# A change to a kernel

A Trainium2 kernel in Tile for eight cores.

## The inputs

From the reference program:

~~~python
kernel_name = 'mk_adj_resnorm_d4_adj_r2_f2ff0d'
~~~

The reference program's inputs, by name, type and shape, before any split over the cores:

~~~text
x: bfloat16 [8, 1024, 128]
adj: bfloat16 [1024, 1024]
L0_gnn_Wg0: bfloat16 [128, 128]
L0_gnn_bg0: bfloat16 [128]
L0_gnn_Wg1: bfloat16 [128, 128]
L0_gnn_bg1: bfloat16 [128]
L0_gnn_Wih: bfloat16 [4, 512, 128]
L0_gnn_Whh: bfloat16 [4, 512, 128]
L0_gnn_bih: bfloat16 [4, 512]
L0_gnn_bhh: bfloat16 [4, 512]
L1_gnn_w1_loop: bfloat16 [128, 128]
L1_gnn_w1_neigh: bfloat16 [128, 128]
L1_gnn_b1: bfloat16 [128]
L1_gnn_w2_loop: bfloat16 [128, 128]
L1_gnn_w2_neigh: bfloat16 [128, 128]
L1_gnn_b2: bfloat16 [128]
L2_gnn_W1: bfloat16 [256, 128]
L2_gnn_b1: bfloat16 [256]
L2_gnn_g1: bfloat16 [256]
L2_gnn_be1: bfloat16 [256]
L2_gnn_W2: bfloat16 [128, 256]
L2_gnn_b2: bfloat16 [128]
L2_gnn_g2: bfloat16 [128]
L2_gnn_be2: bfloat16 [128]
L3_gnn_W: bfloat16 [128, 128]
L3_gnn_a: bfloat16 [256, 1]
~~~

## The kernel

This version passes the check below. Parts that the changes do not touch are left out, as marked.

~~~python
import numpy as np
from concourse import bass, mybir
from concourse.masks import make_identity
from concourse.replica_groups import CoreAddress, get_dma_mask_from_physical, logical_to_physical_core_id
BF = mybir.dt.bfloat16
F32 = mybir.dt.float32
AF = mybir.ActivationFunctionType
OP = mybir.AluOpType
AX = mybir.AxisListType
ET = mybir.EngineType
RG = [list(range(8))]
EPS = 1e-5
FAST_LIMIT = 28.0
IF_ENGINES = [ET.PE, ET.Activation, ET.DVE]
def input_shard_spec():
    return {"x": (("core_a", "core_b", "hbm"), None, None)}
def kernel(tc, ins, outs):
    nc = tc.nc
    out = outs[0]
    V, S, G, T = nc.vector, nc.scalar, nc.gpsimd, nc.tensor
    def mm(o, l, r, start, stop):
        T.matmul(o, lhsT=l, rhs=r, start=start, stop=stop, skip_group_check=True)
    with tc.sbuf_pool(name="const", bufs=1) as cp, tc.sbuf_pool(name="work", bufs=2) as wp, tc.manual_schedule(engines={ET.PE, ET.Activation, ET.DVE}):
        banks = [tc.psum_pool(name="ps", bufs=8)]
        pools = [banks[0].__enter__()]
        def swap_pool(name, bufs):
            if banks[0] is not None:
                banks[0].__exit__(None, None, None)
            banks[0] = tc.psum_pool(name=name, bufs=bufs) if bufs else None
            pools[0] = banks[0].__enter__() if bufs else None
        def ps(shape, dtype=F32):
            return pools[0].tile(shape, dtype, tag="b", name="bank")
        def pair():
            return [ps([128, 4, 128]), ps([128, 4, 128])]
        ident = cp.tile([128, 128], BF, name="ident")
        make_identity(nc, ident[:])
        vrow = cp.tile([10, 128], BF, name="vrow")
        G.dma_start(out=vrow[0:1, :], in_=ins["L1_gnn_b1"].rearrange("(o h) -> o h", o=1))
        G.dma_start(out=vrow[1:2, :], in_=ins["L1_gnn_b2"].rearrange("(o h) -> o h", o=1))
        G.dma_start(out=vrow[2:4, :], in_=ins["L2_gnn_g1"].rearrange("(o h) -> o h", o=2))
        G.dma_start(out=vrow[4:6, :], in_=ins["L2_gnn_be1"].rearrange("(o h) -> o h", o=2))
        G.dma_start(out=vrow[6:7, :], in_=ins["L2_gnn_g2"].rearrange("(o h) -> o h", o=1))
        G.dma_start(out=vrow[7:8, :], in_=ins["L2_gnn_be2"].rearrange("(o h) -> o h", o=1))
        G.dma_start(out=vrow[8:10, :], in_=ins["L3_gnn_a"].rearrange("(o h) z -> o (h z)", o=2))
        x_tok = cp.tile([128, 8, 128], BF, name="x_tok")
        nc.sync.dma_start(out=x_tok[:], in_=ins["x"][0].rearrange("(p k) d -> p k d", k=8))
        wg0 = cp.tile([128, 128], BF, name="wg0")
        S.dma_start(out=wg0[:], in_=ins["L0_gnn_Wg0"][:, :])
        bgr = cp.tile([1, 1, 128], BF, name="bgr")
        S.dma_start(out=bgr[:, 0, :], in_=ins["L0_gnn_bg0"][:].rearrange("(o h) -> o h", o=1))
        adj = cp.tile([128, 8, 1024], BF, name="adj")
        adj_v = ins["adj"][:, :].rearrange("(p k) s -> p k s", k=8)
        for k in range(8):
            nc.sync.dma_start(out=adj[:, k, :], in_=adj_v[:, k, :])
        bg1 = cp.tile([128, 128], BF, name="bg1")
        S.dma_start(out=bg1[:], in_=ins["L0_gnn_bg1"][:].rearrange("(o h) -> o h", o=1).broadcast_to([128, 128]))
        wg1 = cp.tile([128, 128], BF, name="wg1")
        S.dma_start(out=wg1[:], in_=ins["L0_gnn_Wg1"][:, :])
        wih = cp.tile([128, 16, 128], BF, name="wih", tag="wih")
        nc.sync.dma_start(out=wih[:], in_=ins["L0_gnn_Wih"].rearrange("p (g h) d -> h (p g) d", h=128))
        whh = cp.tile([128, 12, 128], BF, name="whh")
        nc.sync.dma_start(out=whh[:], in_=ins["L0_gnn_Whh"][1:4].rearrange("p (g h) d -> h (p g) d", h=128))
        brow = cp.tile([128, 2048], BF, name="brow", tag="brow")
# ... lines 64 to 66 left out
        w1l = cp.tile([128, 128], BF, name="w1l")
        w1n = cp.tile([128, 128], BF, name="w1n")
        w2l = cp.tile([128, 128], BF, name="w2l")
        w2n = cp.tile([128, 128], BF, name="w2n")
        w1r = cp.tile([128, 2, 128], BF, name="w1r")
        w2r = cp.tile([128, 256], BF, name="w2r")
        wx = cp.tile([128, 128], BF, name="wx")
# ... lines 74 to 83 left out
        sel1 = cp.tile([48, 4], F32, name="sel1")
        sel1_d = nc.inline_tensor(w6.reshape(48, 4))
        nc.sync.dma_start(out=sel1[:], in_=sel1_d[:, :])
        w2 = np.tile(np.diag([-1 / 8, 1 / 8]).astype(np.float32), (8, 1))
        sel2 = cp.tile([16, 2], F32, name="sel2")
        sel2_d = nc.inline_tensor(w2)
        nc.sync.dma_start(out=sel2[:], in_=sel2_d[:, :])
        negm = cp.tile([128, 128], BF, name="negm")
        V.memset(negm[:], -1.0)
        onesm = cp.tile([128, 512], BF, name="onesm")
        V.memset(onesm[:], 1.0)
        bg4 = cp.tile([128, 4, 128], BF, name="bg4")
        V.memset(bg4[:], 0.0)
        epsc = cp.tile([128, 2], F32, name="epsc")
        V.memset(epsc[:, 0:1], EPS)
        V.memset(epsc[:, 1:2], 4 * EPS)
        cent = cp.tile([128, 128], BF, name="cent")
        V.tensor_scalar(out=cent[:], in0=ident[:], scalar1=-1.0 / 128, scalar2=None, op0=OP.add)
        ident3 = cp.tile([128, 128], BF, name="ident3")
        V.tensor_scalar(out=ident3[:], in0=ident[:], scalar1=3.0, scalar2=None, op0=OP.mult)
        cent4 = cp.tile([128, 4, 128], BF, name="cent4")
        for i in range(4):
            V.tensor_copy(out=cent4[:, i, :], in_=cent[:])
        onef = cp.tile([128, 128], F32, name="onef")
        V.memset(onef[:], 1.0)
        identf = cp.tile([128, 128], F32, name="identf")
        V.tensor_copy(out=identf[:], in_=ident[:])
        def evac(dst0, src0, dst1, src1):
            V.tensor_copy(out=dst0, in_=src0)
            S.activation(out=dst1, in_=src1, func=AF.Identity)
        dinvd = cp.tile([128, 1], F32, name="dinvd")
        V.memset(dinvd[:], 1.0)
        def preload(func, t):
            S.activation(out=t[:], in_=t[:], func=func, scale=0.0)
        preload(AF.Sigmoid, dinvd)
        def warm(n):
            warm_into(ps([128, 4, 128]), n)
        def warm_into(w_ps, n):
            for i in range(n):
                mm(w_ps[:], ident[:], onesm[:].rearrange("p (a b) -> p a b", a=4), True, True)
        def transpose_half(src, h):
            t_ps = ps([128, 4, 128], BF)
            for k in range(4):
                T.transpose(out=t_ps[:, k, :], in_=src[:, 4 * h + k, :], identity=ident[:])
            return t_ps
        def transpose_tok(src, name, e0=None):
            t = wp.tile([128, 8, 128], BF, name=name, tag="tT")
            p0, p1 = transpose_half(src, 0), transpose_half(src, 1)
            evac(t[:, 0:4, :], p0[:], t[:, 4:8, :], p1[:])
            return t
        xT = cp.tile([128, 8, 128], BF, name="xT")
        w_ps = ps([128, 4, 128])
        for i in range(18):
            mm(w_ps[:, 0, :], negm[:], negm[:], True, True)
        p0, p1 = transpose_half(x_tok, 0), transpose_half(x_tok, 1)
        evac(xT[:, 0:4, :], p0[:], xT[:, 4:8, :], p1[:])
        V.tensor_copy(out=bg4[0:1], in_=bgr[:].broadcast_to([1, 4, 128]))
        def dense_mm(srcT, w, brow_ap):
            z_ps = pair()
            if brow_ap is not None:
                for c in range(2):
                    mm(z_ps[c][:], onesm[:, 0:128], brow_ap, True, False)
            for k in range(8):
                mm(z_ps[k // 4][:, k % 4, :], srcT[:, k, :], w[:], brow_ap is None and k % 4 == 0, k % 4 == 3)
            return z_ps
        def evac_pair(z_ps, name, tag):
            z = wp.tile([128, 8, 128], BF, name=name, tag=tag)
            evac(z[:, 0:4, :], z_ps[0][:], z[:, 4:8, :], z_ps[1][:])
            return z
        adjT = cp.tile([128, 8, 1024], BF, name="adjT")
        adj_s = adj[:].rearrange("p k (q s) -> p k s q", s=8)
        def adj_tr(k, on_s=False):
            a_ps = ps([128, 8, 128], BF)
            for s in range(8):
                T.transpose(out=a_ps[:, s, :], in_=adj_s[:, k, s, :], identity=ident[:])
            dst = adjT[:, :, k * 128:(k + 1) * 128]
            if not on_s:
                V.tensor_copy(out=dst, in_=a_ps[:])
            else:
                S.activation(out=dst, in_=a_ps[:], func=AF.Identity)
        def adj_part(h_ps, z, c, ss, first=None, last=None):
            for s in ss:
                mm(h_ps[c][:], z[:, s, :], adjT[:, s, c * 512:(c + 1) * 512], s == first, s == last)
        def relu_evac(h_ps, dst, bias=None):
            if bias is None:
                V.tensor_scalar(out=dst[:, 0:4, :], in0=h_ps[0][:], scalar1=0.0, scalar2=None, op0=OP.max)
                S.activation(out=dst[:, 4:8, :], in_=h_ps[1][:], func=AF.Relu)
            else:
                V.tensor_scalar(out=dst[:, 0:4, :], in0=h_ps[0][:], scalar1=bias, scalar2=0.0, op0=OP.add, op1=OP.max)
                S.activation(out=dst[:, 4:8, :], in_=h_ps[1][:], func=AF.Relu, bias=bias)
        def adj_tr_split(k):
            for i in range(2):
                a_ps = ps([128, 4, 128], BF)
                for s in range(4):
                    T.transpose(out=a_ps[:, s, :], in_=adj_s[:, k, 4 * i + s, :], identity=ident[:])
                dst = adjT[:, 4 * i:4 * i + 4, k * 128:(k + 1) * 128]
                if i == 0:
                    V.tensor_copy(out=dst, in_=a_ps[:])
                else:
                    S.activation(out=dst, in_=a_ps[:], func=AF.Identity)
        wihT = cp.tile([128, 16, 128], BF, name="wihT", tag="wihT")
        whhT = cp.tile([128, 12, 128], BF, name="whhT")
        def tr_blocks(dst, src, lo, hi):
            t_ps = ps([128, 8, 128], BF)
            for j in range(lo, hi):
                T.transpose(out=t_ps[:, j - lo, :], in_=src[:, j, :], identity=ident[:])
            return lambda: V.tensor_copy(out=dst[:, lo:hi, :], in_=t_ps[:, 0:hi - lo, :])
        adj_tr(0)
        z0_ps = dense_mm(xT, wg0, bg4[:])
# ... lines 193 to 199 left out
        h1 = wp.tile([128, 8, 128], BF, name="h1", tag="h")
# ... lines 201 to 204 left out
        adj_part(h1_ps, z0, 0, range(6, 8), None, 7)
        V.tensor_scalar(out=h1[:, 0:4, :], in0=h1_ps[0][:], scalar1=0.0, scalar2=None, op0=OP.max)
        z1 = wp.tile([128, 8, 128], BF, name="z1", tag="z")
        z1_ps = pair()
        def z1_mm(c):
            for k in range(4 * c, 4 * c + 4):
                mm(z1_ps[c][:, k % 4, :], h1[:, k, :], wg1[:], k % 4 == 0, k % 4 == 3)
            V.tensor_tensor(out=z1[:, 4 * c:4 * c + 4, :], in0=z1_ps[c][:], in1=bg1[:].unsqueeze(1).broadcast_to([128, 4, 128]), op=OP.add)
        adj_part(h1_ps, z0, 1, range(0, 5), 0)
        z1_mm(0)
        adj_part(h1_ps, z0, 1, range(5, 8), None, 7)
        S.activation(out=h1[:, 4:8, :], in_=h1_ps[1][:], func=AF.Relu)
        h2_ps = [ps([128, 8, 64]), ps([128, 8, 64])]
        adjT_pk = adjT[:].rearrange("q s (k p) -> q s k p", k=8)
        def conv2(c, ss):
            for s in ss:
                mm(h2_ps[c][:], z1[:, s, :], adjT_pk[:, s, :, 64 * c:64 * c + 64], s == 0, s == 7)
        hT = cp.tile([128, 1024], BF, name="hT")
# ... lines 223 to 226 left out
        maskT = cp.tile([128, 8, 1024], BF, name="maskT")
        def masks(ks):
            for k in ks:
                V.tensor_scalar(out=maskT[:, k, :], in0=adjT[:, k, :], scalar1=0.0, scalar2=None, op0=OP.not_equal)
        rsum = cp.tile([128, 8], F32, name="rsum")
        csum = cp.tile([128, 8], F32, name="csum")
        def pool_sum(src, dst):
            a = cp.tile([128, 8, 512], F32, name="sumA", tag="att")
            b = cp.tile([128, 8, 256], F32, name="sumB", tag="mn")
            G.tensor_tensor(out=a[:], in0=src[:, :, 0:512], in1=src[:, :, 512:1024], op=OP.add)
            cur, oth, n = a, b, 512
            while n > 1:
                n //= 2
                o = oth[:, :, 0:n] if n > 1 else dst[:].unsqueeze(2)
                G.tensor_tensor(out=o, in0=cur[:, :, 0:n], in1=cur[:, :, n:2 * n], op=OP.add)
                cur, oth = oth, cur
        pool_sum(adj, rsum)
        pool_sum(adjT, csum)
        dgt = wp.tile([128, 8, 128], F32, name="dgt", tag="f4", bufs=1)
        for k in range(8):
            G.tensor_tensor(out=dgt[:, k, :], in0=adjT[:, k, k * 128:(k + 1) * 128], in1=ident[:], op=OP.mult)
        GI, GF, GG, GO = 0, 1, 2, 3
        def windows(hf, p):
            if p == 3:
                return (0, 170) if hf == 0 else (510, 171)
            return hf * 512, 512 // p
        def xview(hf, p, s):
            base, N = windows(hf, p)
            start = base + s
            return hT[:, start:start + p * (N - 1) + 1:p], N
        def part_bias(hf, p, s, fill=0):
            N = windows(hf, p)[1]
            if p == 1:
                t = {g: ps([128, 512]) for g in (GI, GG, GO)}
                dst = {g: t[g][:] for g in t}
            else:
                t = [ps([128, 2, 256]), ps([128, 2, 256])]
                dst = {g: t[g // 2][:, g % 2, 0:N] for g in range(4) if s or g != GF}
            for i in range(fill):
                mm(t[0][:], ident[:], onesm[:].rearrange("p (a b) -> p a b", a=2), True, True)
            for g in dst:
                b = (p - 1) * 4 + g
                mm(dst[g], brow[:, b * 128:(b + 1) * 128], onesm[:, 0:N], p == 1 or g in (GI, GG), False)
            return t, dst
        def part_x(hf, p, s, xt):
            xin, N = xview(hf, p, s)
            for g in xt[1]:
                b = (p - 1) * 4 + g
                mm(xt[1][g], wihT[:, b, :], xin, False, s == 0)
            return xt
        state = {}
        class Step:
            def __init__(self, hf, p, s, xt):
                self.hf, self.p, self.s = hf, p, s
                self.t, self.dst = xt
                self.xin, self.N = xview(hf, p, s)
                self.W = 512 if p == 1 else 256
                self.sfx = ("1" if p == 1 else "") + "ab"[hf]
                self.nb = 1 if p == 1 else 2
            def tile(self, name, two=False):
                return wp.tile([128, 2, self.W] if two else [128, self.W], BF, name=name + self.sfx, bufs=self.nb)
            def part_h(self):
                if self.s > 0:
                    for g in range(4):
                        mm(self.dst[g], whhT[:, (self.p - 2) * 4 + g, :], state[self.hf][1], False, True)
            def gates(self):
                N = self.N
                self.sg, self.gg = self.tile("sg", True), self.tile("gg")
                if self.s > 0:
                    S.activation(out=self.sg[:, :, 0:N], in_=self.t[0][:, :, 0:N], func=AF.Sigmoid)
                else:
                    S.activation(out=self.sg[:, 0, 0:N], in_=self.dst[GI], func=AF.Sigmoid)
                S.activation(out=self.gg[:, 0:N], in_=self.dst[GG], func=AF.Tanh)
            def out_gate(self):
                self.so = self.tile("so")
                S.activation(out=self.so[:, 0:self.N], in_=self.dst[GO], func=AF.Sigmoid)
            def cell(self):
                N = self.N
                self.c = self.tile("c")
                if self.s == 0:
                    V.tensor_tensor(out=self.c[:, 0:N], in0=self.sg[:, 0, 0:N], in1=self.gg[:, 0:N], op=OP.mult)
                else:
                    t1, t2 = self.tile("t1"), self.tile("t2")
                    V.tensor_tensor(out=t1[:, 0:N], in0=self.sg[:, 1, 0:N], in1=state[self.hf][0], op=OP.mult)
                    V.tensor_tensor(out=t2[:, 0:N], in0=self.sg[:, 0, 0:N], in1=self.gg[:, 0:N], op=OP.mult)
                    self.t12 = t1, t2
            def cell_sum(self):
                N = self.N
                if self.s > 0:
                    V.tensor_tensor(out=self.c[:, 0:N], in0=self.t12[0][:, 0:N], in1=self.t12[1][:, 0:N], op=OP.add)
            def tanh_c(self):
                self.th = self.tile("th")
                S.activation(out=self.th[:, 0:self.N], in_=self.c[:, 0:self.N], func=AF.Tanh)
            def hidden(self):
                N = self.N
                if self.s < self.p - 1:
                    hn = self.tile("hn")
                    V.tensor_tensor(out=hn[:, 0:N], in0=self.so[:, 0:N], in1=self.th[:, 0:N], op=OP.mult)
                    state[self.hf] = (self.c[:, 0:N], hn[:, 0:N])
                else:
                    V.tensor_tensor(out=self.xin, in0=self.so[:, 0:N], in1=self.th[:, 0:N], op=OP.mult)
        steps = [(p, s) for p in (1, 2, 3, 4) for s in range(p)]
        bias, xt = {}, {}
        def pre_bias(hf, i, fill=0):
            if i < len(steps):
                bias[hf, i] = part_bias(hf, *steps[i], fill)
        def pre_x(hf, i):
            if i < len(steps):
                xt[hf, i] = part_x(hf, *steps[i], bias[hf, i])
        def tr_gates(p):
            t_ps = ps([128, 8, 128], BF)
            for j in range(4):
                T.transpose(out=t_ps[:, j, :], in_=wih[:, (p - 1) * 4 + j, :], identity=ident[:])
            for j in range(4):
                T.transpose(out=t_ps[:, 4 + j, :], in_=whh[:, (p - 2) * 4 + j, :], identity=ident[:])
            return (lambda: V.tensor_copy(out=wihT[:, (p - 1) * 4:p * 4, :], in_=t_ps[:, 0:4, :]),
                    lambda: V.tensor_copy(out=whhT[:, (p - 2) * 4:(p - 1) * 4, :], in_=t_ps[:, 4:8, :]))
# ... lines 344 to 346 left out
        S.activation(out=hT_pk[:, :, 0:64], in_=h2_ps[0][:], func=AF.Relu)
        pre_x(0, 0)
        conv2(1, range(3, 8))
        A = Step(0, 1, 0, bias[0, 0])
# ... lines 351 to 354 left out
        V.tensor_scalar(out=hT_pk[:, :, 64:128], in0=h2_ps[1][:], scalar1=0.0, scalar2=None, op0=OP.max)
# ... lines 356 to 362 left out
        vcol = cp.tile([128, 10], F32, name="vcol")
        acol = cp.tile([128, 2], BF, name="acol")
        wT = cp.tile([128, 5, 128], BF, name="wT")
        B = Step(1, 1, 0, bias[1, 0])
# ... lines 367 to 373 left out
        x3 = tr_gates(3)
        pre_x(1, 1)
        pre_bias(0, 2)
        mid, end = {1: (x3[1],)}, {1: (x3[0],)}
        for i, (p, s) in list(enumerate(steps))[1:]:
            A, B = Step(0, p, s, bias[0, i]), Step(1, p, s, bias[1, i])
# ... lines 380 to 388 left out
            pre_bias(1, i + 1)
            if not last:
                pre_x(0, i + 1)
                if s > 0:
                    pre_x(1, i + 1)
            if s > 0:
                pre_bias(0, i + 2, 2 if last else 0)
            if i == 2:
                mid[3] = tr_gates(4)
            if i == 5:
                wt_ps = ps([128, 8, 128], BF)
                for t in range(2):
                    T.transpose(out=wt_ps[:, t, :], in_=w1r[:, t, :], identity=ident[:])
                    T.transpose(out=wt_ps[:, 2 + t, :], in_=w2r[:, t * 128:(t + 1) * 128], identity=ident[:])
                T.transpose(out=wt_ps[:, 4, :], in_=wx[:], identity=ident[:])
                T.transpose(out=wt_ps[:, 5, 0:10], in_=vrow[:], identity=ident[0:10, 0:10])
                mid[6] = (lambda: V.tensor_copy(out=wT[:], in_=wt_ps[:, 0:5, :]),
                          lambda: V.tensor_copy(out=vcol[:], in_=wt_ps[:, 5, 0:10]),
                          lambda: V.tensor_copy(out=acol[:], in_=wt_ps[:, 5, 8:10]))
            B.gates()
# ... lines 409 to 419 left out
            B.tanh_c()
            B.hidden()
            if last:
                pre_x(1, i + 1)
            for f in end.get(i, ()):
                f()
        preload(AF.Sqrt, dinvd)
        v1 = pair()
        for k in range(8):
            mm(v1[k // 4][:, k % 4, :], xT[:, k, :], cent[:], k % 4 == 0, False)
        def ln_scale(v_ps, eps):
            st = wp.tile([128, 4, 6], F32, name="ln_st")
            mv = wp.tile([128, 4, 2], F32, name="ln_mv")
            sv = wp.tile([128, 4], F32, name="ln_sv")
            sq = wp.tile([128, 128], BF, name="ln_sq")
            for k in range(4):
                V.bn_stats(out=st[:, k, :], in_=v_ps[0][:, k, :])
                S.activation(out=sq[:], in_=v_ps[1][:, k, :], func=AF.Square, scale=128.0 ** -0.5, accum_out=sv[:, k:k + 1])
            for k in range(4):
                V.bn_aggr(out=mv[:, k, :], in_=st[:, k, :])
            sd = wp.tile([128, 8], F32, name="ln_sd")
            S.activation(out=sd[:, 0:4], in_=mv[:, :, 1], func=AF.Sqrt, bias=eps)
            S.activation(out=sd[:, 4:8], in_=sv[:], func=AF.Sqrt, bias=eps)
            return sd
        def ln_apply(dst, v_ps, sd, num=None):
            rs = wp.tile([128, 8], F32, name="ln_rs")
            V.reciprocal(out=rs[:, 0:4], in_=sd[:, 0:4])
            V.reciprocal(out=rs[:, 4:8], in_=sd[:, 4:8])
            if num is not None:
                V.tensor_tensor(out=rs[:], in0=num[:], in1=rs[:], op=OP.mult)
            for k in range(4):
                V.tensor_scalar(out=dst[:, k, :], in0=v_ps[0][:, k, :], scalar1=rs[:, k:k + 1], scalar2=None, op0=OP.mult)
                S.activation(out=dst[:, 4 + k, :], in_=v_ps[1][:, k, :], func=AF.Copy, scale=rs[:, 4 + k:5 + k])
        SORD = (0, 4, 1, 5, 2, 6, 3, 7)
        def residual(res, idr):
            v_ps = pair()
            for c in range(2):
                mm(v_ps[c][:], idr[:], res[:, 4 * c:4 * c + 4, :], True, False)
            return v_ps
        def add_tok(v_ps, fT, rhs=None):
            for k in range(8):
                mm(v_ps[k // 4][:, k % 4, :], fT[:, k, :], cent[:] if rhs is None else rhs[:], False, k % 4 == 3)
        add_tok(v1, hT_pk)
        x1 = cp.tile([128, 8, 128], BF, name="x1")
        rs1 = ln_scale(v1, epsc[:, 0:1])
        ln_apply(x1, v1, rs1)
        warm(8)
        ax_ps = pair()
        adj_part(ax_ps, x1, 0, SORD[0:4], 0)
        wxT = wT[:, 4, :]
        wa_ps = ps([128, 2])
        mm(wa_ps[:], wxT, acol[:], True, True)
        wc_ps = ps([128, 128])
        mm(wc_ps[:], wxT, cent[:], True, True)
        wa = cp.tile([128, 2], BF, name="wa")
        V.tensor_copy(out=wa[:], in_=wa_ps[:])
        wc = cp.tile([128, 128], BF, name="wc")
        V.tensor_copy(out=wc[:], in_=wc_ps[:])
        waf = cp.tile([128, 2], F32, name="waf")
        V.tensor_copy(out=waf[:], in_=wa[:])
        wsq = cp.tile([128, 2], F32, name="wsq")
        V.tensor_tensor(out=wsq[:], in0=waf[:], in1=waf[:], op=OP.mult)
        adj_part(ax_ps, x1, 1, SORD[0:4], 0)
        n2_ps = ps([128, 2])
        mm(n2_ps[:], onef[:], wsq[:], True, True)
        okc = cp.tile([128, 4], F32, name="okc")
        V.tensor_reduce(out=okc[:, 0:1], in_=n2_ps[:], axis=AX.X, op=OP.max)
        V.tensor_scalar(out=okc[:, 0:1], in0=okc[:, 0:1], scalar1=FAST_LIMIT, scalar2=None, op0=OP.is_lt)
        wab = cp.tile([128, 3, 128], BF, name="wab")
        for i in range(2):
            V.tensor_scalar(out=wab[:, i, :], in0=onesm[:, 0:128], scalar1=waf[:, i:i + 1], scalar2=None, op0=OP.mult)
        V.tensor_scalar(out=wab[:, 2, :], in0=onesm[:, 0:128], scalar1=waf[:, 0:1], scalar2=0.2, op0=OP.mult, op1=OP.mult)
        bad = cp.tile([1, 1], mybir.dt.int32, name="bad")
        V.tensor_scalar(out=bad[:], in0=okc[0:1, 0:1], scalar1=-1.0, scalar2=1.0, op0=OP.mult, op1=OP.add)
        for i, f in ((1, 0.8), (2, -0.8), (3, 0.2)):
            V.tensor_scalar(out=okc[:, i:i + 1], in0=okc[:, 0:1], scalar1=f, scalar2=None, op0=OP.mult)
        adj_part(ax_ps, x1, 0, SORD[4:8], None, SORD[7])
        axT = wp.tile([128, 8, 128], BF, name="axT", tag="h")
        V.tensor_copy(out=axT[:, 0:4, :], in_=ax_ps[0][:])
        x1T = wp.tile([128, 8, 128], BF, name="x1T", tag="tT")
        p0, p1 = transpose_half(x1, 0), transpose_half(x1, 1)
        S.activation(out=x1T[:, 0:4, :], in_=p0[:], func=AF.Identity)
        V.tensor_copy(out=x1T[:, 4:8, :], in_=p1[:])
        g1_ps = pair()
        g1h = wp.tile([128, 8, 128], BF, name="g1h", tag="h")
        y2_ps = pair()
        y2 = wp.tile([128, 8, 128], BF, name="y2", tag="z")
        def dense1(c):
            mm(g1_ps[c][:], w1l[:], x1T[:, 4 * c:4 * c + 4, :], True, False)
            mm(g1_ps[c][:], w1n[:], axT[:, 4 * c:4 * c + 4, :], False, True)
        def dense2(c):
            for k in range(4 * c, 4 * c + 4):
                mm(y2_ps[c][:, k % 4, :], g1h[:, k, :], w2n[:], k % 4 == 0, k % 4 == 3)
        adj_part(ax_ps, x1, 1, SORD[4:6])
        dense1(0)
        adj_part(ax_ps, x1, 1, SORD[6:8], None, SORD[7])
        V.tensor_scalar(out=g1h[:, 0:4, :], in0=g1_ps[0][:], scalar1=vcol[:, 0:1], scalar2=0.0, op0=OP.add, op1=OP.max)
        S.activation(out=axT[:, 4:8, :], in_=ax_ps[1][:], func=AF.Identity)
        dense2(0)
        dense1(1)
        S.activation(out=g1h[:, 4:8, :], in_=g1_ps[1][:], func=AF.Relu, bias=vcol[:, 0:1])
        V.tensor_copy(out=y2[:, 0:4, :], in_=y2_ps[0][:])
        g2_ps = pair()
# ... lines 523 to 526 left out
        S.activation(out=y2[:, 4:8, :], in_=y2_ps[1][:], func=AF.Identity)
        dcol = cp.tile([128, 8], F32, name="dcol")
        deg = cp.tile([128, 8], F32, name="deg")
        dinv = cp.tile([128, 8], F32, name="dinv")
        dhi = wp.tile([128, 8, 128], BF, name="dhi", tag="dm", bufs=1)
        dib = cp.tile([128, 8, 128], BF, name="dib")
        mm(g2_ps[1][:], w2l[:], g1h[:, 4:8, :], True, False)
        V.tensor_reduce(out=dcol[:], in_=dgt[:], axis=AX.X, op=OP.add)
        V.tensor_tensor(out=deg[:], in0=rsum[:], in1=csum[:], op=OP.add)
        V.scalar_tensor_tensor(out=deg[:], in0=deg[:], scalar=1.0, in1=dcol[:], op0=OP.add, op1=OP.subtract)
        S.activation(out=dinv[:], in_=deg[:], func=AF.Sqrt)
        V.reciprocal(out=dinv[:], in_=dinv[:])
        for k in range(4):
            V.tensor_scalar(out=dhi[:, k, :], in0=ident[:], scalar1=dinv[:, k:k + 1], scalar2=None, op0=OP.mult)
            S.activation(out=dhi[:, 4 + k, :], in_=ident[:], func=AF.Copy, scale=dinv[:, 4 + k:5 + k])
        adj_part(g2_ps, y2, 1, range(0, 4))
        adj_part(g2_ps, y2, 0, range(4, 8), None, 7)
        adj_part(g2_ps, y2, 1, range(4, 8), None, 7)
        v2 = residual(x1, ident3)
        g2h = wp.tile([128, 8, 128], BF, name="g2h", tag="h")
        relu_evac(g2_ps, g2h, vcol[:, 1:2])
        add_tok(v2, g2h)
        rs2 = ln_scale(v2, epsc[:, 1:2])
        xs = wp.tile([128, 8, 128], BF, name="xs", tag="z")
        d_ps = pair()
        for c in range(2):
            mm(d_ps[c][:], onesm[:, 0:128], dhi[:, 4 * c:4 * c + 4, :], True, True)
        warm(6)
        ln_apply(xs, v2, rs2, dinv)
        x2 = cp.tile([128, 8, 128], BF, name="x2")
        ln_apply(x2, v2, rs2)
        for c in range(2):
            S.activation(out=dib[:, 4 * c:4 * c + 4, :], in_=d_ps[c][:], func=AF.Identity)
        ag_ps = pair()
        adj_part(ag_ps, xs, 0, SORD[0:4], 0)
        adj_part(ag_ps, xs, 1, SORD[0:4], 0)
        for c in range(2):
            adj_part(ag_ps, xs, c, SORD[4:8])
            for j in range(4):
                k = c * 4 + j
                mm(ag_ps[c][:, j, :], xs[:, k, :], ident[:], False, j == 3)
        agT = wp.tile([128, 8, 128], BF, name="agT", tag="z")
        for c in range(2):
            V.tensor_tensor(out=agT[:, 4 * c:4 * c + 4, :], in0=ag_ps[c][:], in1=dib[:, 4 * c:4 * c + 4, :], op=OP.mult)
        yb = {}
        for c in range(2):
            for t in range(2):
                yb[t, c] = ps([128, 512])
                mm(yb[t, c][:], wT[:, 2 * 0 + t, :], agT[:, 4 * c:4 * c + 4, :], True, True)
        warm(6)
        def exchange(stat, n, sel, m, name, ks, nwarm):
            t_ps = ps([8, 128])
            T.transpose(out=t_ps[0:n, :], in_=stat[:], identity=identf[:])
            mine = wp.tile([n, 128], F32, name=name + "m", bufs=1)
            V.tensor_copy(out=mine[:], in_=t_ps[0:n, :])
            every = wp.tile([8 * n, 128], F32, name=name + "e", bufs=1)
            with tc.collective(replica_groups=RG, shared_outs=[every[:]], sems=1) as cc:
                (recv,) = cc.sems
                inc = cc.remote_dma_broadcast_einops(every[:], mine[:], remote_sem=recv, repeat="R p f -> S (R p) f")
                cc.wait_inc(recv, inc, acquire=[every[:]])
            masks(ks)
            warm(nwarm)
            r_ps = ps([128, m])
            mm(r_ps[:], every[:], sel[:], True, True)
            return r_ps
        def bn_scale_shift(r_ps, nt, gam, bet, name):
            m2 = wp.tile([128, nt], F32, name=name + "q")
            nm = wp.tile([128, nt], F32, name=name + "r")
            S.activation(out=m2[:], in_=r_ps[:, 0:nt], func=AF.Square)
            V.tensor_copy(out=nm[:], in_=r_ps[:, 0:nt])
            var = wp.tile([128, nt], F32, name=name + "v")
            for t in range(nt):
                V.scalar_tensor_tensor(out=var[:, t:t + 1], in0=r_ps[:, nt + t:nt + t + 1], scalar=m2[:, t:t + 1], in1=m2[:, t:t + 1], op0=OP.max, op1=OP.subtract)
            S.activation(out=var[:], in_=var[:], func=AF.Sqrt, bias=epsc[:, 0:1])
            V.reciprocal(out=var[:], in_=var[:])
            sc = wp.tile([128, nt], F32, name=name + "s")
            V.tensor_tensor(out=sc[:], in0=gam, in1=var[:], op=OP.mult)
            sh = wp.tile([128, nt], F32, name=name + "h")
            for t in range(nt):
                V.scalar_tensor_tensor(out=sh[:, t:t + 1], in0=nm[:, t:t + 1], scalar=sc[:, t:t + 1], in1=bet[:, t:t + 1], op0=OP.mult, op1=OP.add)
            return sc, sh
        st1 = wp.tile([128, 6], F32, name="st1", bufs=1)
        b6 = wp.tile([128, 2, 6], F32, name="b6", bufs=1)
        jk = wp.tile([128, 512], BF, name="jk", bufs=1)
        for c in range(2):
            S.activation(out=jk[:], in_=yb[0, c][:], func=AF.Identity, accum_out=st1[:, 2 + 2 * c:3 + 2 * c])
            S.activation(out=jk[:], in_=yb[0, c][:], func=AF.Square, accum_out=st1[:, 3 + 2 * c:4 + 2 * c])
            V.bn_stats(out=b6[:, c, :], in_=yb[1, c][:])
        V.bn_aggr(out=st1[:, 0:2], in_=b6[:])
        V.scalar_tensor_tensor(out=st1[:, 1:2], in0=st1[:, 0:1], scalar=st1[:, 0:1], in1=st1[:, 1:2], op0=OP.mult, op1=OP.add)
        nbe = wp.tile([128, 2], F32, name="nbe", bufs=1)
        V.tensor_copy(out=nbe[:, 0:1], in_=vcol[:, 4:5])
        V.tensor_scalar(out=nbe[:, 1:2], in0=vcol[:, 5:6], scalar1=-1.0, scalar2=None, op0=OP.mult)
        bad_v = nc.values_load(bad[0:1, 0:1], engines=IF_ENGINES, min_val=0, max_val=1)
        r1 = exchange(st1, 6, sel1, 4, "ex1", range(0, 4), 5)
        warm(6)
        sc1, sh1 = bn_scale_shift(r1, 2, vcol[:, 2:4], nbe[:], "b1")
        hb = cp.tile([128, 2, 1024], BF, name="hb", tag="wih")
        q2_ps = pair()
        for c in range(2):
            cs = slice(c * 512, (c + 1) * 512)
            S.activation(out=hb[:, 0, cs], in_=yb[0, c][:], func=AF.Relu, scale=sc1[:, 0:1], bias=sh1[:, 0:1])
            V.tensor_scalar(out=hb[:, 1, cs], in0=yb[1, c][:], scalar1=sc1[:, 1:2], scalar2=sh1[:, 1:2], op0=OP.mult, op1=OP.max)
            for t in range(2):
                mm(q2_ps[c][:], wT[:, 2 * 1 + t, :], hb[:, t, cs], t == 0, t == 1)
        st2 = wp.tile([128, 2], F32, name="st2", bufs=1)
        c6 = wp.tile([128, 2, 6], F32, name="c6", bufs=1)
        q2 = wp.tile([128, 8, 128], BF, name="q2", tag="z")
        for c in range(2):
            V.bn_stats(out=c6[:, c, :], in_=q2_ps[c][:])
            S.activation(out=q2[:, 4 * c:4 * c + 4, :], in_=q2_ps[c][:], func=AF.Identity)
        V.bn_aggr(out=st2[:], in_=c6[:])
        V.scalar_tensor_tensor(out=st2[:, 1:2], in0=st2[:, 0:1], scalar=st2[:, 0:1], in1=st2[:, 1:2], op0=OP.mult, op1=OP.add)
        v3 = residual(x2, ident)
        r2 = exchange(st2, 2, sel2, 2, "ex2", range(4, 8), 5)
        warm(5)
        sc2, sh2 = bn_scale_shift(r2, 1, vcol[:, 6:7], vcol[:, 7:8], "b2")
        csc = wp.tile([128, 128], BF, name="csc", bufs=1)
        V.tensor_scalar(out=csc[:], in0=cent[:], scalar1=sc2[:], scalar2=None, op0=OP.mult)
        shb = wp.tile([128, 128], BF, name="shb", bufs=1)
        S.activation(out=shb[:], in_=onesm[:, 0:128], func=AF.Copy, scale=sh2[:])
        for c in range(2):
            for k in range(4 * c, 4 * c + 4):
                mm(v3[c][:, k % 4, :], q2[:, k, :], csc[:], False, False)
            mm(v3[c][:], shb[:], cent4[:], False, True)
        x3 = cp.tile([128, 8, 128], BF, name="x3")
        rs3 = ln_scale(v3, epsc[:, 0:1])
        warm(9)
        ln_apply(x3, v3, rs3)
        preload(AF.Exp, dinvd)
        banks[0].__exit__(None, None, None)
        banks[0] = None
        n_pool = tc.psum_pool(name="num", bufs=4)
        n_p = n_pool.__enter__()
        n_ps = [n_p.tile([128, 2, 129], F32, tag="b", name="num") for i in range(4)]
        swap_pool("psx", 4)
        x3T = wp.tile([128, 8, 128], BF, name="x3T", tag="tT")
        for c in range(2):
            t_ps = transpose_half(x3, c)
            V.tensor_copy(out=x3T[:, 4 * c:4 * c + 4, :], in_=t_ps[:])
        swap_pool("", 0)
        with tc.If(bad_v == 1):
            swap_pool("psb", 4)
            s_ps = ps([128, 8, 2])
            for k in range(8):
                mm(s_ps[:, k, :], x3T[:, k, :], wa[:], True, True)
            sc = wp.tile([128, 8, 2], F32, name="sc", bufs=1)
            V.tensor_copy(out=sc[:], in_=s_ps[:])
            maskN = cp.tile([128, 8, 1024], BF, name="maskN", tag="mn")
            for k in range(8):
                V.tensor_scalar(out=maskN[:, k, :], in0=adj[:, k, :], scalar1=0.0, scalar2=-1e30, op0=OP.is_equal, op1=OP.mult)
            s2b_ps = pair()
            s2b = wp.tile([128, 1024], BF, name="s2b", bufs=1)
            s2b_n = s2b[:].rearrange("h (p k) -> h k p", k=8)
            for c in range(2):
                mm(s2b_ps[c][:], wab[:, 1, :], x3T[:, 4 * c:4 * c + 4, :], True, True)
                S.activation(out=s2b_n[:, 4 * c:4 * c + 4, :], in_=s2b_ps[c][:], func=AF.Identity)
            sc02 = wp.tile([128, 8], F32, name="sc02", bufs=1)
            V.tensor_scalar(out=sc02[:], in0=sc[:, :, 1], scalar1=0.2, scalar2=None, op0=OP.mult)
            mx = wp.tile([128, 8], F32, name="mx", bufs=1)
            for k in range(8):
                junk = wp.tile([128, 1024], BF, name="junk", tag="uf", bufs=5)
                V.tensor_tensor_reduce(out=junk[:], in0=s2b[:], in1=maskN[:, k, :], scale=1.0, scalar=-3.0e38, op0=OP.add, op1=OP.max, accum_out=mx[:, k:k + 1])
            zz = wp.tile([128, 8], F32, name="zz", bufs=1)
            V.tensor_tensor(out=zz[:], in0=mx[:], in1=sc[:, :, 0], op=OP.add)
            mr = wp.tile([128, 8], F32, name="mr", bufs=1)
            V.scalar_tensor_tensor(out=mr[:], in0=zz[:], scalar=0.2, in1=zz[:], op0=OP.mult, op1=OP.max)
            dm = wp.tile([128, 8, 128], BF, name="dm", tag="dm", bufs=1)
            for k in range(8):
                V.tensor_scalar(out=dm[:, k, :], in0=ident[:], scalar1=mr[:, k:k + 1], scalar2=None, op0=OP.mult)
            rows = {}
            for w in (0, 2):
                for c in range(2):
                    r_ps = ps([128, 512])
                    mm(r_ps[:], wab[:, w, :], x3T[:, 4 * c:4 * c + 4, :], True, False)
                    mm(r_ps[:], negm[:], dm[:, c * 4:(c + 1) * 4, :], False, True)
                    rows[w, c] = r_ps
            for j in range(8):
                u = wp.tile([128, 1024], BF, name="u", tag="uf", bufs=5)
                v = wp.tile([128, 1024], BF, name="v", tag="uf", bufs=5)
                for c in range(2):
                    cs = slice(512 * c, 512 * c + 512)
                    S.activation(out=u[:, cs], in_=rows[0, c][:], func=AF.Exp, bias=sc[:, j, 1:2])
                    S.activation(out=v[:, cs], in_=rows[2, c][:], func=AF.Exp, bias=sc02[:, j:j + 1])
                V.tensor_tensor(out=u[:], in0=u[:], in1=v[:], op=OP.max)
                V.tensor_scalar(out=u[:], in0=u[:], scalar1=1e30, scalar2=None, op0=OP.min)
                V.tensor_tensor(out=maskT[:, j, :], in0=u[:], in1=maskT[:, j, :], op=OP.mult)
            swap_pool("", 0)
        swap_pool("psa", 4)
        s1_ps = pair()
        mm(s1_ps[0][:], wab[:, 0, :], x3T[:, 0:4, :], True, True)
        s_ps = ps([128, 8, 2])
        for k in range(8):
            mm(s_ps[:, k, :], x3T[:, k, :], wa[:], True, True)
        mm(s1_ps[1][:], wab[:, 0, :], x3T[:, 4:8, :], True, True)
        cj = wp.tile([128, 8], F32, name="cj", bufs=1)
        ncj = wp.tile([128, 8], F32, name="ncj", bufs=1)
        bj = wp.tile([128, 8], F32, name="bj", bufs=1)
        ri = wp.tile([128, 8, 128], BF, name="ri", bufs=1)
        whx = wp.tile([128, 8, 129], BF, name="whx", bufs=1)
        whc = wp.tile([128, 8, 129], BF, name="whc", bufs=1)
        S.activation(out=ri[:, 0:4, :], in_=s1_ps[0][:], func=AF.Exp, scale=okc[:, 2:3])
        S.activation(out=cj[:], in_=s_ps[:, :, 1], func=AF.Exp, scale=okc[:, 1:2])
        S.activation(out=ri[:, 4:8, :], in_=s1_ps[1][:], func=AF.Exp, scale=okc[:, 2:3])
        S.activation(out=bj[:], in_=s_ps[:, :, 1], func=AF.Exp, scale=okc[:, 3:4])
        wh_ps = dense_mm(x3T, wc, None)
        warm(5)
        att = cp.tile([128, 8, 1024], BF, name="att", tag="att")
        ri_f = ri[:].rearrange("p k q -> p (k q)")
        PARTS = ((0, 6), (6, 8))
        ACT_J = ((4, 6), ())
        POOL_J = ((0, 3), (0, 3, 5))
        def whx_tile(k):
            S.activation(out=whx[:, k, 0:128], in_=wh_ps[k // 4][:, k % 4, :], func=AF.Copy, scale=bj[:, k:k + 1])
        x4 = cp.tile([128, 8, 128], BF, name="x4")
        rden = wp.tile([128, 8], F32, name="rden", bufs=1)
        v4 = wp.tile([128, 8, 128], F32, name="v4", tag="f4", bufs=1)
        ss4 = wp.tile([128, 8], F32, name="ss4", bufs=1)
        rs4 = wp.tile([128, 8], F32, name="rs4", bufs=1)
        CHUNKS = ((0, 2), (2, 4), (4, 6), (6, 8))
        ev = [cp.tile([128, 7, 128 * (hi - lo)], BF, name="ev%d" % lo, tag=t) for (lo, hi), t in zip(CHUNKS, ("ev", "ev2", "brow", "wihT"))]
        out_v = out.rearrange("r (p k) d -> p r (k d)", k=8)
        def route(arm, src_rank, dst_rank):
            first = arm.logical - arm.logical % 8
            a = logical_to_physical_core_id(first + src_rank, arm.node_id_4)
            b = logical_to_physical_core_id(first + dst_rank, arm.node_id_4)
            return CoreAddress.from_physical(b), get_dma_mask_from_physical(a, b)
# ... lines 754 to 767 left out
        def max_tile(part, j, u, lo, hi):
            V.tensor_scalar(out=u[:, lo:hi], in0=ri_f[:, part + lo:part + hi], scalar1=cj[:, j:j + 1], scalar2=None, op0=OP.max)
        def num_mm(part, j, src, w, first, last):
            for k in range(*PARTS[part]):
                mm(n_ps[k // 2][:, k % 2, :], src[:, j, k * 128:(k + 1) * 128], w[:, j, :], first and k % 2 == 0, last and k % 2 == 1)
        def att_part(part, order, pe_order, hooks={}):
# ... lines 774 to 776 left out
            def product(j):
                E = G if j in POOL_J[part] else V
                E.tensor_tensor(out=att[:, j, base:base + n], in0=us[j][:, 0:n], in1=maskT[:, j, base:base + n], op=OP.mult)
            for j in ACT_J[part]:
                us[j] = wp.tile([128, 768], BF, name="ua", bufs=1, tag={4: "sg1a", 6: "sg1b"}[j])
# ... lines 782 to 785 left out
            for i, j in enumerate(order):
                if j not in ACT_J[part]:
                    us[j] = wp.tile([128, 768], BF, name="uf", bufs=5)
# ... lines 789 to 805 left out
        def norm_sums(lo, hi):
            for i in range(lo // 2, hi // 2):
                V.reciprocal(out=rden[:, 2 * i:2 * i + 2], in_=n_ps[i][:, :, 128])
            for k in range(lo, hi):
                V.scalar_tensor_tensor(out=v4[:, k, :], in0=n_ps[k // 2][:, k % 2, 0:128], scalar=rden[:, k:k + 1], in1=x3[:, k, :], op0=OP.mult, op1=OP.add)
                sq = wp.tile([128, 128], BF, name="ln_sq")
                S.activation(out=sq[:], in_=v4[:, k, :], func=AF.Square, scale=128.0 ** -0.5, accum_out=ss4[:, k:k + 1])
            S.activation(out=rs4[:, lo:hi], in_=ss4[:, lo:hi], func=AF.Sqrt, bias=epsc[:, 0:1])
        def norm_apply(lo, hi, on_v):
            V.reciprocal(out=rs4[:, lo:hi], in_=rs4[:, lo:hi])
            for k in range(lo, hi):
                if k in on_v:
                    V.tensor_scalar(out=x4[:, k, :], in0=v4[:, k, :], scalar1=rs4[:, k:k + 1], scalar2=None, op0=OP.mult)
                else:
                    S.activation(out=x4[:, k, :], in_=v4[:, k, :], func=AF.Copy, scale=rs4[:, k:k + 1])
# ... lines 821 to 830 left out
            def mid():
                norm_apply(0, 4, (0,))
                norm_sums(4, 6)
# ... lines 834 to 843 left out
~~~

## The check

Each version is built for the chip and then run in the instruction-level simulator with its race detector on. The run must end, and the outputs must be finite and agree with the reference within bounds. A version can fail by a data race, a semaphore race, a deadlock, NaN or inf, wrong values, a read of memory that it has not written, or a refusal by the build. The simulator fills memory that was never written with NaN and refuses most reads of bytes that still belong to an earlier tile. Tile gives a tile its slot at its first write; tiles of one tag take their slots in the order in which the code first writes them, while other ready work may be reordered; a deadlock over slots is found when the kernel is built.

## Change 1, to the kernel above

~~~diff
--- before.py
+++ after.py
@@ -1,3 +1,4 @@
+from functools import partial
 import numpy as np
 from concourse import bass, mybir
 from concourse.masks import make_identity
@@ -96,6 +97,8 @@
         V.memset(bg4[:], 0.0)
         epsc = cp.tile([128, 2], F32, name="epsc")
         V.memset(epsc[:, 0:1], EPS)
+        mhalf = cp.tile([128, 8], F32, name="mhalf")
+        V.memset(mhalf[:], -0.5)
         V.memset(epsc[:, 1:2], 4 * EPS)
         cent = cp.tile([128, 128], BF, name="cent")
         V.tensor_scalar(out=cent[:], in0=ident[:], scalar1=-1.0 / 128, scalar2=None, op0=OP.add)
@@ -230,7 +233,8 @@
                 V.tensor_scalar(out=maskT[:, k, :], in0=adjT[:, k, :], scalar1=0.0, scalar2=None, op0=OP.not_equal)
         rsum = cp.tile([128, 8], F32, name="rsum")
         csum = cp.tile([128, 8], F32, name="csum")
-        def pool_sum(src, dst):
+        sum_rest = []
+        def pool_sum(src, dst, later):
             a = cp.tile([128, 8, 512], F32, name="sumA", tag="att")
             b = cp.tile([128, 8, 256], F32, name="sumB", tag="mn")
             G.tensor_tensor(out=a[:], in0=src[:, :, 0:512], in1=src[:, :, 512:1024], op=OP.add)
@@ -238,10 +242,14 @@
             while n > 1:
                 n //= 2
                 o = oth[:, :, 0:n] if n > 1 else dst[:].unsqueeze(2)
-                G.tensor_tensor(out=o, in0=cur[:, :, 0:n], in1=cur[:, :, n:2 * n], op=OP.add)
+                step = partial(G.tensor_tensor, out=o, in0=cur[:, :, 0:n], in1=cur[:, :, n:2 * n], op=OP.add)
+                if n < later:
+                    sum_rest.append(step)
+                else:
+                    step()
                 cur, oth = oth, cur
-        pool_sum(adj, rsum)
-        pool_sum(adjT, csum)
+        pool_sum(adj, rsum, 0)
+        pool_sum(adjT, csum, 64)
         dgt = wp.tile([128, 8, 128], F32, name="dgt", tag="f4", bufs=1)
         for k in range(8):
             G.tensor_tensor(out=dgt[:, k, :], in0=adjT[:, k, k * 128:(k + 1) * 128], in1=ident[:], op=OP.mult)
@@ -423,10 +431,11 @@
                 pre_x(1, i + 1)
             for f in end.get(i, ()):
                 f()
-        preload(AF.Sqrt, dinvd)
         v1 = pair()
         for k in range(8):
             mm(v1[k // 4][:, k % 4, :], xT[:, k, :], cent[:], k % 4 == 0, False)
+        def rsqrt(out, v, eps):
+            G.scalar_tensor_tensor(out=out, in0=v, scalar=eps, in1=mhalf[:, 0:out.shape[-1]], op0=OP.add, op1=OP.pow)
         def ln_scale(v_ps, eps):
             st = wp.tile([128, 4, 6], F32, name="ln_st")
             mv = wp.tile([128, 4, 2], F32, name="ln_mv")
@@ -437,19 +446,19 @@
                 S.activation(out=sq[:], in_=v_ps[1][:, k, :], func=AF.Square, scale=128.0 ** -0.5, accum_out=sv[:, k:k + 1])
             for k in range(4):
                 V.bn_aggr(out=mv[:, k, :], in_=st[:, k, :])
-            sd = wp.tile([128, 8], F32, name="ln_sd")
-            S.activation(out=sd[:, 0:4], in_=mv[:, :, 1], func=AF.Sqrt, bias=eps)
-            S.activation(out=sd[:, 4:8], in_=sv[:], func=AF.Sqrt, bias=eps)
-            return sd
-        def ln_apply(dst, v_ps, sd, num=None):
-            rs = wp.tile([128, 8], F32, name="ln_rs")
-            V.reciprocal(out=rs[:, 0:4], in_=sd[:, 0:4])
-            V.reciprocal(out=rs[:, 4:8], in_=sd[:, 4:8])
+            rs = [wp.tile([128, 4], F32, name="ln_rs%d" % c) for c in range(2)]
+            rsqrt(rs[0][:], mv[:, :, 1], eps)
+            rsqrt(rs[1][:], sv[:], eps)
+            return rs
+        def ln_apply(dst, v_ps, rs, num=None):
             if num is not None:
-                V.tensor_tensor(out=rs[:], in0=num[:], in1=rs[:], op=OP.mult)
+                rn = [wp.tile([128, 4], F32, name="ln_rn%d" % c) for c in range(2)]
+                for c in range(2):
+                    V.tensor_tensor(out=rn[c][:], in0=num[:, 4 * c:4 * c + 4], in1=rs[c][:], op=OP.mult)
+                rs = rn
             for k in range(4):
-                V.tensor_scalar(out=dst[:, k, :], in0=v_ps[0][:, k, :], scalar1=rs[:, k:k + 1], scalar2=None, op0=OP.mult)
-                S.activation(out=dst[:, 4 + k, :], in_=v_ps[1][:, k, :], func=AF.Copy, scale=rs[:, 4 + k:5 + k])
+                V.tensor_scalar(out=dst[:, k, :], in0=v_ps[0][:, k, :], scalar1=rs[0][:, k:k + 1], scalar2=None, op0=OP.mult)
+                S.activation(out=dst[:, 4 + k, :], in_=v_ps[1][:, k, :], func=AF.Copy, scale=rs[1][:, k:k + 1])
         SORD = (0, 4, 1, 5, 2, 6, 3, 7)
         def residual(res, idr):
             v_ps = pair()
@@ -462,7 +471,10 @@
         add_tok(v1, hT_pk)
         x1 = cp.tile([128, 8, 128], BF, name="x1")
         rs1 = ln_scale(v1, epsc[:, 0:1])
+        for f in sum_rest:
+            f()
         ln_apply(x1, v1, rs1)
+        preload(AF.Exp, dinvd)
         warm(8)
         ax_ps = pair()
         adj_part(ax_ps, x1, 0, SORD[0:4], 0)
@@ -534,8 +546,7 @@
         V.tensor_reduce(out=dcol[:], in_=dgt[:], axis=AX.X, op=OP.add)
         V.tensor_tensor(out=deg[:], in0=rsum[:], in1=csum[:], op=OP.add)
         V.scalar_tensor_tensor(out=deg[:], in0=deg[:], scalar=1.0, in1=dcol[:], op0=OP.add, op1=OP.subtract)
-        S.activation(out=dinv[:], in_=deg[:], func=AF.Sqrt)
-        V.reciprocal(out=dinv[:], in_=dinv[:])
+        rsqrt(dinv[:], deg[:], 0.0)
         for k in range(4):
             V.tensor_scalar(out=dhi[:, k, :], in0=ident[:], scalar1=dinv[:, k:k + 1], scalar2=None, op0=OP.mult)
             S.activation(out=dhi[:, 4 + k, :], in_=ident[:], func=AF.Copy, scale=dinv[:, 4 + k:5 + k])
@@ -589,22 +600,19 @@
             r_ps = ps([128, m])
             mm(r_ps[:], every[:], sel[:], True, True)
             return r_ps
-        def bn_scale_shift(r_ps, nt, gam, bet, name):
+        def bn_rs(r_ps, nt, gam, name):
             m2 = wp.tile([128, nt], F32, name=name + "q")
-            nm = wp.tile([128, nt], F32, name=name + "r")
             S.activation(out=m2[:], in_=r_ps[:, 0:nt], func=AF.Square)
-            V.tensor_copy(out=nm[:], in_=r_ps[:, 0:nt])
+            ng = wp.tile([128, nt], F32, name=name + "r")
+            V.tensor_tensor(out=ng[:], in0=r_ps[:, 0:nt], in1=gam, op=OP.mult)
             var = wp.tile([128, nt], F32, name=name + "v")
             for t in range(nt):
                 V.scalar_tensor_tensor(out=var[:, t:t + 1], in0=r_ps[:, nt + t:nt + t + 1], scalar=m2[:, t:t + 1], in1=m2[:, t:t + 1], op0=OP.max, op1=OP.subtract)
-            S.activation(out=var[:], in_=var[:], func=AF.Sqrt, bias=epsc[:, 0:1])
-            V.reciprocal(out=var[:], in_=var[:])
-            sc = wp.tile([128, nt], F32, name=name + "s")
-            V.tensor_tensor(out=sc[:], in0=gam, in1=var[:], op=OP.mult)
-            sh = wp.tile([128, nt], F32, name=name + "h")
-            for t in range(nt):
-                V.scalar_tensor_tensor(out=sh[:, t:t + 1], in0=nm[:, t:t + 1], scalar=sc[:, t:t + 1], in1=bet[:, t:t + 1], op0=OP.mult, op1=OP.add)
-            return sc, sh
+            rs = wp.tile([128, nt], F32, name=name + "i")
+            rsqrt(rs[:], var[:], epsc[:, 0:1])
+            return rs, ng
+        def bn_shift(sh, rs, ng, bet, t):
+            V.scalar_tensor_tensor(out=sh[:, t:t + 1], in0=ng[:, t:t + 1], scalar=rs[:, t:t + 1], in1=bet[:, t:t + 1], op0=OP.mult, op1=OP.add)
         st1 = wp.tile([128, 6], F32, name="st1", bufs=1)
         b6 = wp.tile([128, 2, 6], F32, name="b6", bufs=1)
         jk = wp.tile([128, 512], BF, name="jk", bufs=1)
@@ -620,7 +628,12 @@
         bad_v = nc.values_load(bad[0:1, 0:1], engines=IF_ENGINES, min_val=0, max_val=1)
         r1 = exchange(st1, 6, sel1, 4, "ex1", range(0, 4), 5)
         warm(6)
-        sc1, sh1 = bn_scale_shift(r1, 2, vcol[:, 2:4], nbe[:], "b1")
+        rs_1, ng1 = bn_rs(r1, 2, vcol[:, 2:4], "b1")
+        sh1 = wp.tile([128, 2], F32, name="b1h")
+        sc1 = wp.tile([128, 2], F32, name="b1s")
+        V.tensor_tensor(out=sc1[:], in0=vcol[:, 2:4], in1=rs_1[:], op=OP.mult)
+        for t in range(2):
+            bn_shift(sh1, rs_1, ng1, nbe, t)
         hb = cp.tile([128, 2, 1024], BF, name="hb", tag="wih")
         q2_ps = pair()
         for c in range(2):
@@ -640,9 +653,11 @@
         v3 = residual(x2, ident)
         r2 = exchange(st2, 2, sel2, 2, "ex2", range(4, 8), 5)
         warm(5)
-        sc2, sh2 = bn_scale_shift(r2, 1, vcol[:, 6:7], vcol[:, 7:8], "b2")
+        rs_2, ng2 = bn_rs(r2, 1, vcol[:, 6:7], "b2")
+        sh2 = wp.tile([128, 1], F32, name="b2h")
         csc = wp.tile([128, 128], BF, name="csc", bufs=1)
-        V.tensor_scalar(out=csc[:], in0=cent[:], scalar1=sc2[:], scalar2=None, op0=OP.mult)
+        V.tensor_scalar(out=csc[:], in0=cent[:], scalar1=rs_2[:], scalar2=vcol[:, 6:7], op0=OP.mult, op1=OP.mult)
+        bn_shift(sh2, rs_2, ng2, vcol[:, 7:8], 0)
         shb = wp.tile([128, 128], BF, name="shb", bufs=1)
         S.activation(out=shb[:], in_=onesm[:, 0:128], func=AF.Copy, scale=sh2[:])
         for c in range(2):
@@ -653,18 +668,17 @@
         rs3 = ln_scale(v3, epsc[:, 0:1])
         warm(9)
         ln_apply(x3, v3, rs3)
-        preload(AF.Exp, dinvd)
+        x3T = wp.tile([128, 8, 128], BF, name="x3T", tag="tT")
+        t3 = [ps([128, 4, 128], BF) for c in range(2)]
+        for k in SORD:
+            T.transpose(out=t3[k // 4][:, k % 4, :], in_=x3[:, k, :], identity=ident[:])
+        for c in range(2):
+            V.tensor_copy(out=x3T[:, 4 * c:4 * c + 4, :], in_=t3[c][:])
         banks[0].__exit__(None, None, None)
         banks[0] = None
         n_pool = tc.psum_pool(name="num", bufs=4)
         n_p = n_pool.__enter__()
         n_ps = [n_p.tile([128, 2, 129], F32, tag="b", name="num") for i in range(4)]
-        swap_pool("psx", 4)
-        x3T = wp.tile([128, 8, 128], BF, name="x3T", tag="tT")
-        for c in range(2):
-            t_ps = transpose_half(x3, c)
-            V.tensor_copy(out=x3T[:, 4 * c:4 * c + 4, :], in_=t_ps[:])
-        swap_pool("", 0)
         with tc.If(bad_v == 1):
             swap_pool("psb", 4)
             s_ps = ps([128, 8, 2])
~~~

### Trace

1. Hunks in order.
- Import of `partial`.
- `mhalf` [128,8] F32 in `cp`, memset to -0.5.
- `pool_sum` gains `later`; steps with `n < later` go to `sum_rest`. Tags "att" and "mn".
- `preload(AF.Sqrt, dinvd)` removed. New `rsqrt` on `G`, `(v+eps)**mhalf`.
- `ln_scale` returns two [128,4] tiles `ln_rs0`, `ln_rs1`; `ln_apply` takes them and, with `num`, makes `ln_rn0`, `ln_rn1`.
- `sum_rest` runs after `rs1`; the Exp preload moves up after `ln_apply(x1, ...)`.
- `dinv` comes from `rsqrt`.
- `bn_scale_shift` is split into `bn_rs` and `bn_shift`; both callers are rewritten.
- The x3 transposes move into the old 8-bank pool, before it closes; pool "psx" is gone.

2. Does the deferred tree keep its operands? For `pool_sum(adjT, csum, 64)`, a holds 512 columns. n=256: o = b[:, :, 0:256], input a, executed. n=128: o = a, input b, executed. n=64: o = b, input a, executed, since 64 < 64 is false. n=32, 16, 8, 4, 2, 1 are appended. `partial` evaluates `o`, `cur` and `n` when it is made, so late binding of the loop names does not enter. n=32 reads b[0:64], which n=64 wrote; n=1 writes `dst[:].unsqueeze(2)`, shape [128,8,1], against slices of width 1. With later=0 the first call defers nothing. The tree is unchanged.

3. Can another tile take the slots of a and b while six steps are pending? Tags "att" and "mn" have one slot each. The first call's sumA and sumB are finished before the second call's first writes. The next users are `maskN` inside the If and `att` after it, both later in the code than `for f in sum_rest`. The releases depend on all accessors, including the deferred ones. No tile is first written under either tag between, in the printed lines.

4. Is `csum` complete when read? `V.tensor_tensor(out=deg[:], in0=rsum[:], in1=csum[:], ...)` comes well after the `sum_rest` loop. The write of `csum` is therefore traced earlier, and the read gets a semaphore on Pool's n=1 step. Consecutive Pool steps read only partitions their own Q7 core wrote, so the Trainium skill's warning about Pool instructions reading another core's partitions does not apply; the reduction runs along the free axis.

5. Are the operands of `rsqrt` reachable and of matching shape? The inputs are `mv[:, :, 1]` [128,4], `sv[:]` [128,4], `deg[:]` [128,8] and `var[:]` [128,2] or [128,1]. All are SBUF F32 tiles. This matters because the Trainium skill's PSUM page says GpSimd cannot touch PSUM; `r_ps` and `v_ps` never reach `rsqrt`. `mhalf[:, 0:out.shape[-1]]` gives widths 4, 4, 8, 2, 1, each equal to its output. The scalar is `epsc[:, 0:1]`, `epsc[:, 1:2]` or the float 0.0. All of `mhalf` is memset before any use. Whether Pool accepts `scalar_tensor_tensor` with `OP.pow` is something the Trainium skill does not say; it stays a remaining risk of a build refusal, with no printed line against it.

6. Are the values right? Old: 1/sqrt(v+eps); new: (v+eps)^-0.5. Is any base negative or zero? `sv` sums squares, `mv[...,1]` is a variance, and `var` is max(E2, m2) - m2, not below 0; each gets eps added. `deg` is rsum+csum+1-diagonal, the same number whose square root was taken before. The domain is not widened.

7. The layer-norm tiles. `rs[0]` serves tokens k=0..3 on V with `rs[0][:, k:k+1]`, formerly columns 0..3. `rs[1]` serves 4..7 on S with `rs[1][:, k:k+1]`, formerly `rs[:, 4+k:5+k]`. For num=dinv, c=0 takes dinv[:, 0:4] and c=1 takes 4:8, matching. Is `rs2` damaged by the first call, since it is used twice? The first call writes products into `rn` and rebinds its local `rs`; the tiles in `rs2` are untouched, so `ln_apply(x2, v2, rs2)` reads the plain scale. Slots: rs1 in 0, rs2 in 1, rs3 in 0 again after x1's scalings have read rs1. No loop of waits.

8. Could moving work to Pool make a cycle with the fixed order of PE, Activation and DVE? V issues bn_aggr, Pool computes, V and S then read in `ln_apply`. The deferred sums need only earlier Pool output. At `dinv`, V writes `deg`, Pool writes `dinv`, then V and S make `dhi`. In the exchange, r1 or r2 is consumed by S and V, Pool makes rs after that. Every edge goes forward in code order; Pool is not in the manual set, but its dependencies still hold.

9. Batch norm algebra. Old shift: nm*(gam*rs)+bet; new: ng = r_ps*gam, then ng*rs+bet. Equal up to rounding. `ng` for b1: [128,2] PSUM input and `vcol[:, 2:4]` in SBUF, one PSUM tensor only. S's Square and V's multiply touch the same `r_ps` bank; Tile serialises a same-bank pair of engines, as the old copy also relied on. `sc1` = vcol[:, 2:4]*rs_1; t=0 and t=1 write both columns of `sh1`. For b2, `csc` = cent*rs_2*vcol[:, 6:7] with two F32 pointer scalars, sharing the dtype as the Trainium skill's Vector pages require; `sh2` column 0 is written by `bn_shift(..., 0)` before `shb` reads it.

10. The x3 transposes. `t3` is two bf16 tiles [128,4,128], 1 KiB per partition each, from the 8-slot pool. SORD order 0,4,1,5,2,6,3,7 alternates banks; k//4 and k%4 fill all eight positions once. Does an interleaved transpose clear anything needed? It clears written bits, not data, and neither bank accumulates. Each output has 128 two-byte elements at an aligned offset, so pairs are whole words. PSUM slots: `v3` holds two, and `warm(9)` takes one that is released; at most a few of eight are in use.

11. Pool closing. After the two copies, `banks[0].__exit__` and `banks[0] = None`. Pool "num" takes 4 banks; in the If, `swap_pool("psb", 4)` finds None and opens 4, total 8. `swap_pool("", 0)` closes it, then "psa" opens 4. Does a new bank overrun `t3`? `x3T` copies are traced readers of those tiles, and the later first write must wait for their release. The removed psx calls left the same None state.

12. Activation tables. The preload writes `dinvd`, exp(0)=1, and nothing printed reads it as data. `norm_sums` still uses Sqrt, whose load is placed by the compiler. `preload(AF.Sqrt, ...)` has no consumer of values. The left-out tail with att_part is untouched by the change.

13. Space: about 32 B for mhalf, 128 B for ln_rn, and a few 32-byte scalars, offset by the removed ln_sd; small growth.

14. Weighing: no race, stale read or wrong index was found. The riskiest new access is Pool's pow reading `mv[:, :, 1]` and `mhalf`; the full memset `V.memset(mhalf[:], -0.5)` and the SBUF F32 tiles close its data side, and only the legality of the operation on Pool stays open. The forecast is a pass.

Verdict before the run: it passes the check (chance of passing: 83 in 100).

### Result

The version was refused by the build.

~~~text
ValueError: I-1017: Engine Pool is invalid for TensorScalarPtr instruction. Must be DVE. A scalar_tensor_tensor runs only on the Vector engine (DVE), and the compiler refuses the program. Use nc.vector.scalar_tensor_tensor
~~~

## Trying a fix

The message says that a TensorScalarPtr instruction was given to engine Pool and must be on DVE, because scalar_tensor_tensor runs only there. In the printed code every such call is on V except the one in `rsqrt`, which change 1 added as `G.scalar_tensor_tensor`. Step 5 left that legality open. All of its uses inherit the fault: two in `ln_scale`, one for `dinv` and one in `bn_rs`. The repair has to supply an engine that accepts the instruction. Changing the helper's one line mends every caller and still replaces the Sqrt activations and reciprocals by a power. Reverting the callers would undo the change.

~~~diff
--- before.py
+++ after.py
@@ -436,5 +436,5 @@
             mm(v1[k // 4][:, k % 4, :], xT[:, k, :], cent[:], k % 4 == 0, False)
         def rsqrt(out, v, eps):
-            G.scalar_tensor_tensor(out=out, in0=v, scalar=eps, in1=mhalf[:, 0:out.shape[-1]], op0=OP.add, op1=OP.pow)
+            V.scalar_tensor_tensor(out=out, in0=v, scalar=eps, in1=mhalf[:, 0:out.shape[-1]], op0=OP.add, op1=OP.pow)
         def ln_scale(v_ps, eps):
             st = wp.tile([128, 4, 6], F32, name="ln_st")
~~~

The helper now issues the form on the engine that the message requires, with the same operands and widths 4, 4, 8, 2 and 1. Each call stands after its input's writer and before its readers, so the fixed V order gains no backward wait, and no tile is added. The engine refusal may have hidden another about `OP.pow` or a later fault in the moved transposes. Both weigh less than the direct cure, so a pass is expected. Chance of passing: 85 in 100.

The patched version stopped with an error in the simulator.

~~~text
concourse.bass_interp.WorkerFailure: Worker process crashed during simulation: 1 (exit code 1), 2 (exit code 1), 3 (exit code 1), 4 (exit code 1), 5 (exit code 1), 6 (exit code 1), 7 (exit code 1), 8 (exit code 1)
Worker 1 raised NotImplementedError: DVE TensorScalarPtr wait:S[DVE_88]>=110 out=[dt.float32@ln_rs0_1015_set:[[4, 128], [1, 4]]] in=[dt.float32@ln_mv_1000_set+1:[[8, 128], [2, 4]], dt.float32@epsc_171_set:[[2, 128], [1, 1]], dt.float32@mhalf_173_set:[[8, 128], [1, 4]]] op0=AluOpType.add reverse0=False op1=AluOpType.pow reverse1=False apply_transpose=False is_tensor_scalar_addr=False is_scalar_tensor_tensor=True is_tensor_tensor_scan=False negate_second_output=False  update:S[DVE_88]++1 layer=timed_kernel: pow has no VectorE implementation on trn2 (neuron-cc rejects it); use GpSimd
(The other workers' errors are in this exception's `raised`, and on stderr.)
~~~

### A second try, on top of the first

The first try cured the engine refusal, but it stepped onto a second limit that the first message hid: its remedy moved the power to V. All eight workers crashed. Worker 1's message names a DVE TensorScalarPtr writing `ln_rs0`, with op0 add, op1 pow and inputs `ln_mv`, `epsc` and `mhalf`, and says that pow has no VectorE implementation on trn2 and needs GpSimd. The fused form runs only on DVE and its second operation only on GpSimd, so no engine can run it. The repair has to split it in the helper. `V.tensor_scalar` adds `eps`, which may be a column of `epsc` or 0.0, and `G.tensor_tensor` raises the sum to `mhalf`, both plain forms of two operands. Every caller goes through that helper, so no other printed line needs the change.

~~~diff
--- before.py
+++ after.py
@@ -436,5 +436,6 @@
             mm(v1[k // 4][:, k % 4, :], xT[:, k, :], cent[:], k % 4 == 0, False)
         def rsqrt(out, v, eps):
-            V.scalar_tensor_tensor(out=out, in0=v, scalar=eps, in1=mhalf[:, 0:out.shape[-1]], op0=OP.add, op1=OP.pow)
+            V.tensor_scalar(out=out, in0=v, scalar1=eps, scalar2=None, op0=OP.add)
+            G.tensor_tensor(out=out, in0=out, in1=mhalf[:, 0:out.shape[-1]], op=OP.pow)
         def ln_scale(v_ps, eps):
             st = wp.tile([128, 4, 6], F32, name="ln_st")
~~~

Addition with a column or a number as scalar is a form V handles elsewhere, and Pool already runs `tensor_tensor`; the message points pow there. The power overwrites its own F32 SBUF elements one for one, after the traced addition, and all operands have equal widths. No tile is added, and every edge runs forward in code order. The open risks are pow in this Pool form and a later fault not reached yet; a pass remains likely. Chance of passing: 85 in 100.

The patched version passed the check.

The pass confirms that splitting `rsqrt` answers both messages and that pow on Pool is accepted as `tensor_tensor`; the patched version was not run on a chip. The patch cures the fault. It gives up a Pool-only helper: the addition is on V, in an instruction of its own. The second try calls pow on V a limit "that the first message hid", but the failing version had no pow on V; the first try put it there.

## Why change 1 failed

`G` is `nc.gpsimd`, and the build's message allows a `scalar_tensor_tensor` only on the Vector engine, so each call of `rsqrt` breaks the rule whatever its shapes or values. Before the change nothing met it: the square roots were `S.activation` calls with `AF.Sqrt`, followed by `V.reciprocal`.

The simulator's message gives the second rule: pow has no VectorE implementation on trn2. The first rule keeps the fused form off Pool, and the second keeps this operation off V. The two halves must therefore be separate instructions, with the power on Pool. The addition is a plain `tensor_scalar`, which V already runs with other operands. The pass bears out that pow itself was not what the build refused on Pool.

On a chip. The build refuses this version, so no program exists and nothing reaches a chip.

The trace in hindsight. Step 5 stopped short. It reached the exact line and left legality open: it "stays a remaining risk of a build refusal, with no printed line against it". Step 14 then forecast a pass with that question unanswered, and that forecast is the false conclusion. Two doubts were joined there, the instruction form and the operation. On Pool the form was at fault and pow was not; on V it was the reverse, as the first try found.

The printed code gave a warning. In the passing kernel every printed `scalar_tensor_tensor` is a `V.` call, as in `deg`, `var` and `v4`, while the arithmetic that it prints on `G` is `tensor_tensor` only. Nor does it print `OP.pow` on any engine. Among the printed lines the call was thus a new pairing of engine and instruction, with a new operation inside it. That proves neither rule, but it lowers the odds.

Step 8 traced dependencies of a Pool instruction that never got built. Its order still serves: the patched version's power also runs on Pool, between work of V and S.

To carry over. When a change moves arithmetic to another engine, check the instruction form and the ALU operation against that engine separately, apart from operand memory and shapes. `scalar_tensor_tensor` is refused on Pool and pow on the Vector engine, so a fused form that needs both must be split. A form that the printed kernel issues only through `V` is a reason to lower the odds.
